# A change to a kernel

A Trainium2 kernel in raw Bass. Each change is traced through the code before it is run; then its result is given, and at the end why.

## The inputs

The reference program's inputs, by name, type and shape:

~~~text
x: float32 [4, 1024, 1024]
ctx_2048: float32 [4, 1024, 1024]
L0_xattn_w: float32 [1024]
L0_xattn_u: float32 [1024]
L0_ffn_router_w: float32 [8, 1024]
L0_ffn_w1: float32 [8, 1024, 256]
L0_ffn_w2: float32 [8, 256, 1024]
L0_ffn_w3: float32 [8, 1024, 256]
~~~

## The kernel

This version passes the check below. Parts that the changes do not touch are left out, as marked.

~~~python
from contextlib import ExitStack
import concourse.bass as bass
from concourse import mybir
ALU = mybir.AluOpType
ACT = mybir.ActivationFunctionType
AX_X = mybir.AxisListType.X
F32 = mybir.dt.float32
BF16 = mybir.dt.bfloat16
I32 = mybir.dt.int32
U32 = mybir.dt.uint32
P = 128
EPS = 1e-5
U_CAP = 50.0
DMA = 16
class Signal:
    def __init__(self, handle):
        self.handle, self.count = handle, 0
class Streams:
# ... lines 19 to 21 left out
    def put(self, engine, instruction, signal=None, by=1):
        self.lists[engine].append((instruction, signal, by))
        if signal is None:
            return None
        signal.count += by
        return signal, signal.count
    def wait(self, engine, *marks):
        for mark in marks:
            if mark is None:
                continue
            signal, value = mark
            if self.passed.get((engine, signal), 0) < value:
                self.passed[engine, signal] = value
                self.lists[engine].append((None, signal, value))
    def emit(self, name, engine):
        for instruction, signal, number in self.lists[name]:
            if instruction is None:
                engine.wait_ge(signal.handle, number)
                continue
            made = instruction(engine)
            if signal is not None:
                made.then_inc(signal.handle, number)
def wkv_moe(nc, x, ctx, decay, bonus, router, w1, w2, w3, out):
    B, T, D = x.shape
    E, _, FF = w1.shape
    TOPK = 2
    TOKENS = B * T
    UNIT = 512
    UT = UNIT // P
    UNITS = TOKENS // UNIT
    PER_ROW = T // UNIT
    J = D // P
    GROUPS = 2
    GT = TOKENS // GROUPS
    GTILES = GT // P
    GUNITS = UNITS // GROUPS
    SPARE = E - 1
    KT = GT * TOPK // P + SPARE
    REGION = GT // P + 1
    GREG = E * REGION + SPARE
    FC = FF // P
# ... lines 63 to 65 left out
    out_rows = out.rearrange("b t d -> (b t) d")
    sorted_x = nc.dram_tensor("sorted_x", [GROUPS * GREG * P, D], BF16, kind="Internal").ap()
    expert_y = [nc.dram_tensor(f"expert_y{g}", [KT * P, D], BF16, kind="Internal").ap() for g in range(GROUPS)]
    residual = nc.dram_tensor("residual", [TOKENS, D], F32, kind="Internal").ap()
    with ExitStack() as stack:
        def sb(name, shape, dt):
            return stack.enter_context(nc.sbuf_tensor(name, shape, dt))
        def sig(name):
            return Signal(stack.enter_context(nc.semaphore(name)))
        w13_sb = sb("w13_sb", [P, E * J * 2 * FF], BF16)
        w2_sb = sb("w2_sb", [P, E * FC * D], BF16)
        XUNITS, NSLOTS = 3, 6
        XSLOTS = XUNITS * UT
        x_sb = sb("x_sb", [P, (XUNITS - 1) * UT, D], F32)
        ek_odd = sb("ek_odd", [P, 2 * UT * D], F32)
# ... lines 81 to 85 left out
        xn_sb = sb("xn_sb", [P, NSLOTS, D], BF16)
        ek_even = w2_sb[:, :].bitcast(F32)
        ek_all = [b.rearrange("p (s i d) -> p s i d", s=2, i=UT) for b in (ek_even, ek_odd[:, :])]
        LATE = UT * D * 2 // (J * 2 * FF)
        x_third = w13_sb[:, (E - LATE) * J * 2 * FF:].bitcast(F32).rearrange("p (i d) -> p i d", i=UT)
        assert UNITS % XUNITS == XUNITS - 1
# ... lines 92 to 94 left out
        def x_tile(t):
            return x_unit(t // UT)[:, t % UT, :]
        ident = sb("ident", [P, P], F32)
        ident_b = sb("ident_b", [P, P], BF16)
# ... lines 99 to 116 left out
        top_f = sb("top_f", [P, TOPK, UT], F32)
        chosen = sb("chosen", [P, TOPK, UT, E], F32)
        mask_b = sb("mask_b", [P, UT, E], BF16)
        before_cnt = sb("before_cnt", [P, GTILES + 1, E], BF16)
        gap = sb("gap", [P, 3, UT], F32)
        place = sb("place", [P, UT, E], F32)
        picked = sb("picked", [P, TOPK, UT, E], F32)
        place_f = sb("place_f", [P, TOPK, UT], F32)
        iota_e = sb("iota_e", [P, E], F32)
        iota_p = sb("iota_p", [P, E], F32)
        weight_sb = sb("weight_sb", [P, TOKENS // P, TOPK], F32)
        place_i = sb("place_i", [P, TOKENS // P, TOPK], I32)
        expert_sb = sb("expert_sb", [P, TOKENS // P, TOPK], F32)
        pad_f = sb("pad_f", [P, E], F32)
        pad_i = sb("pad_i", [P, GROUPS, E], I32)
        cnt_sb = sb("cnt_sb", [P, GROUPS, E], F32)
        table_i = sb("table_i", [P, GROUPS, 2, KT], I32)
        region_row = sb("region_row", [P, GROUPS, E], F32)
        TAB = (GTILES + 2) * E + 2 * E + 3 * KT + 2 * KT * E + 2 * E + GTILES + (E + 1) * GTILES * TOPK
        tab = sb("tab", [P, TAB], F32)
        XS, YB, PICKS = 8, 4, NSLOTS // TOPK
        ek_b = ek_odd[:, :].bitcast(BF16)
# ... lines 139 to 147 stand in the diff
        res_slots += [scan_f[:, 0:D], scan_f[:, D:2 * D], x1t_sb[:, :, :].rearrange("p a b -> p (a b)"),
                      den_sb[:, 0:2, :].rearrange("p a b -> p (a b)")]
        CB = len(res_slots)
        bank = [stack.enter_context(nc.psum_tensor(f"bank{i}", [P, 512], F32)) for i in range(8)]
        ps_e, ps_b, ps_x, ps_v, ps_score, ps_small = bank[0], bank[1], bank[2:4], bank[4:6], bank[6], bank[7]
        s_const, s_setup_dma, s_setup_pe, s_setup_dve, s_setup_act = map(
            sig, ("s_const", "s_setup_dma", "s_setup_pe", "s_setup_dve", "s_setup_act"))
        s_x = [sig(f"s_x_in{i}") for i in range(XSLOTS)]
        s_v = [sig(f"s_v_in{i}") for i in range(2 * UT)]
        s_spill = [sig(f"s_spill{i}") for i in range(2)]
        s_stats, s_norm1, s_nmr1, s_exp, s_ev, s_ev_dve = map(
            sig, ("s_stats", "s_norm1", "s_nmr1", "s_exp", "s_ev", "s_ev_dve"))
        s_te, s_tv, s_tx, s_router, s_back = map(sig, ("s_te", "s_tv", "s_tx", "s_router", "s_back"))
        s_scan, s_den, s_num, s_log, s_inv, s_y, s_x1t, s_x1 = map(
            sig, ("s_scan", "s_den", "s_num", "s_log", "s_inv", "s_y", "s_x1t", "s_x1"))
        s_sum_xy, s_x1t_act = sig("s_sum_xy"), sig("s_x1t_act")
        s_route, s_norm2, s_nmr2, s_soft, s_xn, s_rank = map(
            sig, ("s_route", "s_norm2", "s_nmr2", "s_soft", "s_xn", "s_rank"))
        s_scatter = [sig(f"s_scatter{i}") for i in range(NSLOTS)]
        s_pad, s_zero, s_w13 = sig("s_pad"), sig("s_zero"), sig("s_w13")
        s_w2 = sig("s_w2")
        s_table, s_total = sig("s_table"), sig("s_total")
        s_xs = [sig(f"s_xs{i}") for i in range(XS)]
        s_h, s_silu, s_gate, s_ht, s_htc, s_yp, s_ya, s_yd = map(
            sig, ("s_h", "s_silu", "s_gate", "s_ht", "s_htc", "s_yp", "s_ya", "s_yd"))
        s_yout = [sig(f"s_yout{i}") for i in range(YB)]
        s_res = [sig(f"s_res{i}") for i in range(CB)]
        s_pick = [sig(f"s_pick{i}") for i in range(PICKS)]
        s_out = [sig(f"s_out{i}") for i in range(8)]
        s_sum = sig("s_sum")
        S = Streams(("sync", "gpsimd", "scalar", "vector", "tensor"))
        put, wait = S.put, S.wait
# ... lines 180 to 197 left out
        diagonal(ident_b, ALU.not_equal, 1.0)
# ... lines 199 to 205 left out
        put("scalar", lambda a: a.dma_start(den_sb[0:J, 0, 0:P], decay.rearrange("(j p) -> j p", p=P)),
            s_setup_dma, DMA)
        put("scalar", lambda a: a.dma_start(den_sb[J:2 * J, 0, 0:P], bonus.rearrange("(j p) -> j p", p=P)),
            s_setup_dma, DMA)
        small_in = put("scalar", lambda a: a.dma_start(router_rows, router[:, :]), s_setup_dma, DMA)
        wait("tensor", const, small_in)
        for j in range(J):
            put("tensor", lambda t, j=j: t.transpose(ps_small[:, j * E:(j + 1) * E],
                                                     router_rows[:, j * P:(j + 1) * P], ident[0:E, 0:E]))
        turned = put("tensor", lambda t: t.transpose(ps_b[:, 0:2 * J], rows, ident[0:2 * J, 0:2 * J]),
                     s_setup_pe)
        wait("vector", const, turned)
        router_in = put("vector", lambda v: v.tensor_copy(
            router_t[:, :, 0:E], ps_small[:, 0:J * E].rearrange("p (j e) -> p j e", j=J)), s_setup_dve)
        put("vector", lambda v: v.tensor_copy(
            chan[:, :, :], ps_b[:, 0:2 * J].rearrange("p (s j) -> p s j", s=2)), s_setup_dve)
        wait("vector", (s_setup_dve, s_setup_dve.count))
        put("vector", lambda v: v.tensor_scalar(chan_k[:, 2, :], chan[:, 1, :], 0.0, -1.0, ALU.max, ALU.mult),
# ... lines 224 to 233 left out
        for j in range(J):
            summed = put("tensor", lambda t, j=j: t.matmul(ps_small[:, 0:E], ones_f, router_t[:, j, 0:E],
# ... lines 236 to 238 left out
        router_summed = put("vector", lambda v: v.tensor_copy(router_sum[:, :], ps_small[:, 0:E]), s_setup_dve)
        wait("vector", chan_ready)
        for g in range(GROUPS):
            regions = put("gpsimd", lambda q, g=g: q.iota(
                region_row[:, g, :], pattern=[[REGION * P, E]], base=g * GREG * P, channel_multiplier=0,
# ... lines 244 to 246 left out
        zeroed = None
        for g in range(GROUPS):
            for t in range(SPARE):
                row = (g * GREG + E * REGION + t) * P
                zeroed = put("sync", lambda s, row=row: s.dma_start(sorted_x[row:row + P, :], xn_sb[:, 0, :]),
                             s_zero, DMA)
        w13 = w13_sb[:, :].rearrange("p (e c f) -> p e c f", e=E, c=J)
        w2v = w2_sb[:, :].rearrange("p (e c d) -> p e c d", e=E, c=FC)
        def load_w13(e, part):
            w = (w1, w3)[part]
            return put("gpsimd", lambda g: g.dma_start(
                w13[:, e, :, part * FF:(part + 1) * FF], w[e].rearrange("(c p) f -> p c f", p=P)), s_w13, DMA)
        def load_w2(e):
            return put("gpsimd", lambda g, e=e: g.dma_start(
                w2v[:, e, :, :], w2[e].rearrange("(c p) d -> p c d", p=P)), s_w2, DMA)
        x_in, v_in, stat, nrm, nmr, e_in, ev_in = {}, {}, {}, {}, {}, {}, {}
        te, tv, tx, den, num, inv, ym, x1t, x1m, routed_pe = {}, {}, {}, {}, {}, {}, {}, {}, {}, {}
        carried, scanned, added, spilled, squared, xn_m, scattered, copied_scores, route = (
            {}, {}, {}, {}, {}, {}, {}, {}, {})
        TENSOR_ADDS = (1, 2, 3, 6)
        N = UNITS * J
        def load_x(t):
            wait("sync", spilled.get(t // UT - XUNITS), xn_m.get(t - XSLOTS))
            x_in[t] = put("sync", lambda s: s.dma_start(x_tile(t), x_rows[t * P:(t + 1) * P, :]),
                          s_x[t % XSLOTS], DMA)
        def load_ctx(t):
            u, i = divmod(t, UT)
            wait("sync", tv.get((u - 2) * J + J - 1))
            v_in[t] = put("sync", lambda s: s.dma_start(ek_all[u % 2][:, 1, i, :], ctx_rows[t * P:(t + 1) * P, :]),
                          s_v[t % (2 * UT)], DMA)
        def first_norm(t):
            k = t % XSLOTS
            wait("vector", x_in[t], nmr.get(t - XSLOTS), nrm.get(t - XSLOTS))
            for h in range(2):
                mark = put("vector", lambda v, h=h: v.bn_stats(stats[:, t % 2, 6 * h:6 * h + 6],
                                                               x_tile(t)[:, h * 512:(h + 1) * 512]), s_stats)
            wait("vector", mark)
            stat[t] = put("vector", lambda v: v.bn_aggr(mv[:, k, :], stats[:, t % 2, :]), s_stats)
        def first_std(t):
            k = t % XSLOTS
            wait("scalar", stat[t], const, nmr.get(t - XSLOTS))
# ... lines 288 to 292 left out
            wait("gpsimd", nrm[t], e_in.get((t - XSLOTS, 1)))
            nmr[t] = put("gpsimd", lambda g: g.tensor_scalar(norm1[:, k, 2:3], mv[:, k, 0:1], norm1[:, k, 1:2],
                                                             -1.0, ALU.mult, ALU.mult), s_nmr1)
        def half(h):
            return slice(h * D // 2, (h + 1) * D // 2)
        def exponential(t, h):
            u, i, k = t // UT, t % UT, t % XSLOTS
            wait("scalar", nmr[t], tv.get((u - 2) * J + J - 1))
            e_in[t, h] = put("scalar", lambda a: a.activation(
                ek_all[u % 2][:, 0, i, half(h)], x_tile(t)[:, half(h)], ACT.Exp,
                bias=norm1[:, k, 2:3], scale=norm1[:, k, 1:2]), s_exp)
        def weigh_ctx(t, h, engine="gpsimd", signal=s_ev):
            u, i = divmod(t, UT)
            wait(engine, e_in[t, h], v_in[t])
            buf = ek_all[u % 2]
            ev_in[t, h] = put(engine, lambda g: g.tensor_tensor(
                buf[:, 1, i, half(h)], buf[:, 0, i, half(h)], buf[:, 1, i, half(h)], ALU.mult), signal)
        def turn(n):
            u, j = divmod(n, J)
            buf = ek_all[u % 2]
            for part, (dst, marks, free, done, s) in enumerate((
                    (ps_e, e_in, den.get(n - 1), te, s_te), (ps_v[n % 2], ev_in, num.get(n - 2), tv, s_tv))):
# ... lines 315 to 317 left out
                for i in range(UT):
                    done[n] = put("tensor", lambda t, i=i, dst=dst, part=part: t.transpose(
                        dst[:, i * P:(i + 1) * P], buf[:, part, i, j * P:(j + 1) * P], ident[:, :]),
                        s if i == UT - 1 else None)
        def turn_x(n):
            u, j = divmod(n, J)
            wait("tensor", x1t.get(n - 2))
            for i in range(UT):
                tx[n] = put("tensor", lambda t, i=i: t.matmul(
                    ps_x[n % 2][:, i * P:(i + 1) * P], x_unit(u)[:, i, j * P:(j + 1) * P], ident[:, :],
                    is_transpose=True, start=(i == 0), stop=(i == UT - 1 and not on_tensor(n)),
                    skip_group_check=True), s_tx if i == UT - 1 else None)
        def scan_exp(n):
# ... lines 331 to 333 left out
            scan(n, 0, ps_e, te[n])
        def scan(n, part, src, turned_m):
            j, first = n % J, (n // J) % PER_ROW == 0
            sums = scan_sb[:, n % 2, part, :]
            wait("vector", turned_m, carried.get(n))
# ... lines 339 to 343 left out
        def add_bonus(n, part, src, dst, signal):
            j = n % J
            wait("vector", scanned[n, part])
# ... lines 347 to 349 left out
        def make_den(n):
            wait("vector", ym.get(n - ND))
            den[n] = add_bonus(n, 0, ps_e, den_sb, s_den)
            scan(n, 1, ps_v[n % 2], tv[n])
        def make_num(n):
            wait("vector", added.get(n - ND))
# ... lines 356 to 367 left out
        def quotient(n):
            wait("gpsimd", inv[n], num[n])
# ... lines 370 to 373 left out
        def add_residual(n):
            wait("vector", tx[n], ym[n], routed_pe.get(n - 2), router_summed, summed)
            x1t[n] = added[n] = put("vector", lambda v: v.tensor_tensor(
                x1t_sb[:, n % 2, :], ps_x[n % 2][:, :], num_sb[:, n % ND, :], ALU.add), s_x1t)
        def accumulate(n):
            wait("tensor", ym[n])
# ... lines 380 to 382 left out
        def keep_sum(n):
            wait("scalar", added[n], routed_pe.get(n - 2), summed)
            x1t[n] = put("scalar", lambda a: a.activation(x1t_sb[:, n % 2, :], ps_x[n % 2][:, :], ACT.Copy),
                         s_x1t_act)
        def turn_back(n):
            u, j = divmod(n, J)
            wait("tensor", x1t[n], x1m.get(n - 1))
            if j == 0:
                wait("tensor", copied_scores.get(u - 1))
# ... lines 392 to 399 left out
        def keep_x1(n):
            u, j = divmod(n, J)
            wait("scalar", routed_pe[n])
# ... lines 403 to 405 left out
        def spill(u):
            wait("sync", x1m[u * J + J - 1])
# ... lines 408 to 410 left out
        def second_mean(u):
            wait("vector", routed_pe[u * J + J - 1], xn_m.get((u - 1) * UT + UT - 1))
            copied_scores[u] = put("vector", lambda v: v.tensor_copy(
                sc_sb[:, :, :], ps_score[:, 0:UT * R1].rearrange("p (i e) -> p i e", i=UT)), s_route)
            wait("vector", copied_scores[u])
            route["mean", u] = put("vector", lambda v: v.tensor_scalar(negmean[:, :], sc_sb[:, :, E], -1.0 / D,
                                                                       None, ALU.mult), s_route)
        def square(t):
            u, i = divmod(t, UT)
            wait("scalar", x1m[u * J + J - 1], route["mean", u], *scattered.get(t - NSLOTS, ()))
            if t < NSLOTS:
                wait("scalar", zeroed)
            squared[t] = put("scalar", lambda a: a.activation(
                xn_sb[:, t % NSLOTS, :], x_tile(t), ACT.Square, bias=negmean[:, i:i + 1],
                accum_out=sumsq[:, i:i + 1]), s_norm2)
        def second_std(u):
            wait("scalar", squared[u * UT + UT - 1], route.get(("soft", u - 1)))
            mark = put("scalar", lambda a: a.activation(norm2[:, 0, :], sumsq[:, :], ACT.Ln, scale=1.0 / D,
# ... lines 429 to 433 left out
            route["nmr", u] = put("vector", lambda v: v.tensor_tensor(norm2[:, 2, :], negmean[:, :], norm2[:, 1, :],
                                                                      ALU.mult), s_nmr2)
        def best_two(u):
            wait("vector", route["mean", u])
            for i in range(UT):
                mark = put("vector", lambda v, i=i: v.scalar_tensor_tensor(
                    out=score[:, i, :], in0=router_sum[:, :], scalar=negmean[:, i:i + 1],
                    in1=sc_sb[:, i, 0:E], op0=ALU.mult, op1=ALU.add), s_route)
# ... lines 442 to 449 left out
        def choices(u):
            wait("vector", route["best", u])
            mark = put("vector", lambda v: v.tensor_copy(
                top_f[:, :, :], top_i[:, :, 0:TOPK].rearrange("p i k -> p k i")), s_route)
# ... lines 454 to 456 left out
            for k in range(TOPK):
                mark = put("vector", lambda v, k=k: v.tensor_tensor(
                    chosen[:, k, :, :], iota_e[:, :].unsqueeze(1).to_broadcast([P, UT, E]),
                    top_f[:, k, :].unsqueeze(2).to_broadcast([P, UT, E]), ALU.is_equal), s_route)
            wait("vector", mark, route.get(("rank", u - 1)))
            mark = put("vector", lambda v: v.tensor_tensor(mask_b[:, :, :], chosen[:, 0, :, :], chosen[:, 1, :, :],
                                                           ALU.add), s_route)
            for i in range(UT):
                g = (u % GUNITS) * UT + i
                wait("vector", mark)
                if g == 0:
                    wait("vector", route.get(("total", u // GUNITS - 1)))
                mark = put("vector", lambda v, i=i, g=g: v.tensor_tensor(
                    before_cnt[:, g + 1, :], before_cnt[:, g, :], mask_b[:, i, :], ALU.add), s_route)
            route["mask", u] = mark
        def rank_tokens(u):
            wait("tensor", route["mask", u], route.get(("place", u - 1)), router_summed,
                 route.get(("counted", u // GUNITS - 1)))
            for i in range(UT):
                g = (u % GUNITS) * UT + i
                dst = ps_small[:, i * E:(i + 1) * E]
                put("tensor", lambda t, i=i, dst=dst: t.matmul(dst, before_b[:, :], mask_b[:, i, :],
                                                               start=True, stop=False, skip_group_check=True))
                route["rank", u] = put("tensor", lambda t, g=g, dst=dst: t.matmul(
                    dst, ones_b[:, :], before_cnt[:, g, :], start=False, stop=True, skip_group_check=True),
                    s_rank)
        def normed_row(t):
            u, i = divmod(t, UT)
            wait("scalar", route["nmr", u], squared[t])
            xn_m[t] = put("scalar", lambda a: a.activation(
                xn_sb[:, t % NSLOTS, :], x_tile(t), ACT.Identity, bias=norm2[:, 2, i:i + 1],
                scale=norm2[:, 1, i:i + 1]), s_xn)
        def score_gap(u):
            wait("vector", route["std", u])
            mark = put("vector", lambda v: v.tensor_tensor(gap[:, 0, :], top[:, :, 1], top[:, :, 0], ALU.subtract),
                       s_soft)
            wait("vector", mark)
            mark = put("vector", lambda v: v.tensor_tensor(gap[:, 0, :], gap[:, 0, :], norm2[:, 1, :], ALU.mult),
# ... lines 495 to 497 left out
        def places(u):
            g, t0 = u // GUNITS, u * UT
            wait("vector", route["rank", u])
            mark = put("vector", lambda v: v.tensor_tensor(
                place[:, :, :], ps_small[:, 0:UT * E].rearrange("p (i e) -> p i e", i=UT),
                region_row[:, g, :].unsqueeze(1).to_broadcast([P, UT, E]), ALU.add), s_route)
            route["place", u] = mark
            wait("vector", mark)
            for k in range(TOPK):
                mark = put("vector", lambda v, k=k: v.tensor_tensor(
                    picked[:, k, :, :], chosen[:, k, :, :], place[:, :, :], ALU.mult), s_route)
            wait("vector", mark)
            mark = put("vector", lambda v: v.tensor_reduce(
                place_f[:, :, :], picked[:, :, :, :].rearrange("p k i e -> p (k i) e"), AX_X, ALU.add), s_route)
            wait("vector", mark)
            route["rows", u] = put("vector", lambda v: v.tensor_copy(
                place_i[:, t0:t0 + UT, :], place_f[:, :, :].rearrange("p k i -> p i k")), s_route)
        def weights(u):
            t0 = u * UT
            wait("vector", route["exp", u])
            mark = put("vector", lambda v: v.tensor_scalar(gap[:, 2, :], gap[:, 1, :], 1.0, None, ALU.add), s_soft)
# ... lines 519 to 521 left out
            put("vector", lambda v: v.tensor_copy(weight_sb[:, t0:t0 + UT, 0], gap[:, 0, :]), s_soft)
            route["soft", u] = put("vector", lambda v: v.tensor_tensor(
                weight_sb[:, t0:t0 + UT, 1], gap[:, 0, :], gap[:, 1, :], ALU.mult), s_soft)
        def scatter(t, k):
            wait("gpsimd", route["rows", t // UT], xn_m[t])
            scattered[t] = (put("gpsimd", lambda q: q.indirect_dma_start(
                out=sorted_x, out_offset=bass.IndirectOffsetOnAxis(ap=place_i[:, t, k:k + 1], axis=0),
                in_=xn_sb[:, t % NSLOTS, :], in_offset=None), s_scatter[t % NSLOTS], DMA),)
        def count_group(g):
            u = (g + 1) * GUNITS - 1
            wait("tensor", route["place", u], route["mask", u])
            route["total", g] = put("tensor", lambda t: t.matmul(
                ps_small[:, 0:E], ones_b[:, :], before_cnt[:, GTILES, :], start=True, stop=True), s_total)
            wait("vector", route["total", g])
            route["counted", g] = put("vector", lambda v: v.tensor_copy(cnt_sb[:, g, :], ps_small[:, 0:E]), s_table)
            wait("vector", route["counted", g])
            mark = put("vector", lambda v: v.scalar_tensor_tensor(
                out=pad_f[:, :], in0=cnt_sb[:, g, :], scalar=float(g * GREG * P), in1=iota_p[:, :],
                op0=ALU.add, op1=ALU.add), s_table)
            wait("vector", mark)
            route["pad rows", g] = put("vector", lambda v: v.tensor_copy(pad_i[:, g, :], pad_f[:, :]), s_table)
        def pad_expert(g, e):
            t = (g + 1) * GTILES - 1
            wait("gpsimd", route["pad rows", g], xn_m[t])
            route["pad", g] = put("gpsimd", lambda q: q.indirect_dma_start(
                out=sorted_x, out_offset=bass.IndirectOffsetOnAxis(ap=pad_i[:, g, e:e + 1], axis=0),
                in_=xn_sb[:, t % NSLOTS, :], in_offset=None), s_pad, DMA)
            if e == E - 1:
                scattered[t] = scattered[t] + (route["pad", g],)
        def group_scattered(g):
            last = (g + 1) * GTILES
            return [scattered[t][0] for t in range(last - NSLOTS, last)]
        def table_steps(g):
# ... lines 555 to 563 left out
            steps, over, tiles, upto, one, kk, past, prod, row, exp_ = (
                space((M,)), space((E, M)), space((E,)), space((E,)), space((E,)), space((KT,)),
                space((KT, E)), space((KT, E)), space((KT,)), space((KT,)))
            C = GTILES * TOPK
# ... lines 568 to 570 left out
            def constants():
                wait("gpsimd", route.get(("table", g - 1)), route["counted", g])
# ... lines 573 to 575 left out
                made.append(put("gpsimd", lambda q: q.iota(kk, pattern=[[1, KT]], base=0, channel_multiplier=0,
                                                           allow_small_or_imprecise_dtypes=True), s_const))
            rows_i = place_i[:, g * GTILES:(g + 1) * GTILES, :].rearrange("p t k -> p (t k)")
            group_experts = expert_sb[:, g * GTILES:(g + 1) * GTILES, :].rearrange("p t k -> p (t k)")
            arithmetic = [
                lambda v: v.tensor_tensor(over, cnt_sb[:, g, :].unsqueeze(2).to_broadcast([P, E, M]),
                                          steps.unsqueeze(1).to_broadcast([P, E, M]), ALU.is_gt),
                lambda v: v.tensor_reduce(tiles, over, AX_X, ALU.add),
                lambda v: v.tensor_tensor_scan(out=upto, data0=one, data1=tiles, initial=0.0,
                                               op0=ALU.mult, op1=ALU.add),
                lambda v: v.tensor_tensor(past, kk.unsqueeze(2).to_broadcast([P, KT, E]),
                                          upto.unsqueeze(1).to_broadcast([P, KT, E]), ALU.is_ge),
                lambda v: v.tensor_reduce(exp_, past, AX_X, ALU.add),
                lambda v: v.tensor_tensor(move, upto, tiles, ALU.subtract),
                lambda v: v.scalar_tensor_tensor(out=move, in0=move, scalar=float(P), in1=region_row[:, g, :],
                                                 op0=ALU.mult, op1=ALU.subtract),
                lambda v: v.tensor_tensor(same, group_experts.unsqueeze(2).to_broadcast([P, C, E]),
                                          iota_e[:, :].unsqueeze(1).to_broadcast([P, C, E]), ALU.is_equal),
                lambda v: v.tensor_tensor(same, same, move.unsqueeze(1).to_broadcast([P, C, E]), ALU.mult),
                lambda v: v.tensor_reduce(shift, same, AX_X, ALU.add),
                lambda v: v.tensor_scalar(tiles, tiles, -1.0, float(REGION), ALU.mult, ALU.add),
                lambda v: v.tensor_tensor(prod, past, tiles.unsqueeze(1).to_broadcast([P, KT, E]), ALU.mult),
                lambda v: v.tensor_reduce(row, prod, AX_X, ALU.add),
                lambda v: v.tensor_tensor(row, row, kk, ALU.add),
                lambda v: v.tensor_scalar(table_i[:, g, 0, :], row, float(P), float(g * GREG * P),
                                          ALU.mult, ALU.add),
                lambda v: v.tensor_scalar(table_i[:, g, 1, :], exp_, float(E - 1), None, ALU.min)]
            def step(fn):
                wait("vector", made[0])
                route["table", g] = put("vector", fn, s_table)
                wait("vector", route["table", g])
            def shift_rows():
                wait("vector", *group_scattered(g))
# ... lines 609 to 614 stand in the diff
        PADS = {j: 1 for j in range(12, 12 + E)}
        def finish(u, j):
            t0 = u * UT
            if j == 4:
                if u < UNITS - 2:
                    spill(u)
                best_two(u)
            if j == 5:
                choices(u)
            if 3 <= j < 6:
                square(t0 + j - 3)
            if j == 6:
                rank_tokens(u)
                square(t0 + 3)
                second_std(u)
                score_gap(u)
                places(u)
            for i, at in enumerate(NORMED):
                if j == at:
                    normed_row(t0 + i)
            if j == 7:
                if u % GUNITS == GUNITS - 1:
                    count_group(u // GUNITS)
                weights(u)
            for _ in range(SCATTERS.get(j, 0)):
                i, k = divmod(dispatched.setdefault(("scatters", u), 0), TOPK)
                scatter(t0 + i, k)
                dispatched["scatters", u] += 1
            if u % GUNITS == GUNITS - 1:
                for _ in range(PADS.get(j, 0)):
                    pad_expert(u // GUNITS, dispatched.setdefault(("pads", u), 0))
                    dispatched["pads", u] += 1
# ... lines 647 to 659 left out
            load_ctx(t)
        for t in range(UT, 2 * UT):
            load_x(t)
        for t in range(UT, 2 * UT):
            load_ctx(t)
        for t in range(2 * UT, 3 * UT):
            load_x(t)
        for t in range(UT):
            first_norm(t)
            first_std(t)
            exponential(t, 0)
        for h in range(2):
            for t in range(UT):
                if h:
                    exponential(t, h)
                if t % 2 == 0 or h:
                    weigh_ctx(t, h)
                else:
# ... lines 678 to 683 stand in the diff
            if n < N:
                turn(n)
                scan_exp(n)
            if u >= 1 and j == 3:
                second_mean(u - 1)
            if 0 <= n - 1 < N:
                quotient(n - 1)
            if 0 <= n - 2 < N:
                accumulate(n - 2) if on_tensor(n - 2) else add_residual(n - 2)
            if 0 <= n - 1 < N:
                turn_x(n - 1)
            if 0 <= n - 4 < N:
                keep_x1(n - 4)
            if 0 <= n - 3 < N:
                turn_back(n - 3)
            if n < N:
                make_den(n)
            for age in range(1, 4):
                if u >= age:
                    finish(u - age, j + (age - 1) * J)
            if u + 1 < UNITS:
                prepare(u + 1, j)
            if 1 <= u < UNITS:
                prepare(u, j + J)
            if 0 <= n - 2 < N and on_tensor(n - 2):
                keep_sum(n - 2)
            if n < N:
                make_num(n)
                divide(n)
            for i, at in enumerate(NORMED):
                v = u + 2 - at // J
                if j == at % J and 3 <= v < UNITS:
                    load_x(v * UT + i)
            if j == 1 and 2 <= u + 1 < UNITS:
                for i in range(UT):
# ... lines 719 to 853 stand in the diff
            c, odd = divmod(m - KT - 3, 2)
            if c >= 0 and not odd and c < GTILES:
                pick(c)
            if c >= 1 and not odd and c - 1 < GTILES:
                add_rows(c - 1)
                load_residual(c - 1 + CB)
        for t in range(GTILES, TOKENS // P):
            pick(t)
            if t > GTILES:
                add_rows(t - 1)
                load_residual(t - 1 + CB)
        add_rows(TOKENS // P - 1)
        for s in (*s_out, *s_yout, *s_spill, *s_scatter, s_pad, s_zero):
            wait("sync", (s, s.count))
        block = stack.enter_context(nc.Block())
        block.sync(lambda e: S.emit("sync", e))
        block.gpsimd(lambda e: S.emit("gpsimd", e))
        block.scalar(lambda e: S.emit("scalar", e))
# ... lines 872 to 874 left out
def kernel(**inputs):
# ... lines 876 to 881 left out
    for name in _INS:
        a = _np.ascontiguousarray(inputs[name])
        arrays[f"in_{name}_dram"] = a
        args.append(nc.dram_tensor(f"in_{name}_dram", a.shape, _mybir.dt.from_np(a.dtype), kind="ExternalInput").ap())
# ... lines 886 to 889 left out
~~~

## The check

Each version is built for the chip and then run in the instruction-level simulator with its race detector on. The run must end, and the outputs must be finite and agree with the reference within bounds. A version can fail by a data race, a semaphore race, a deadlock, NaN or inf, wrong values, a read of memory that it has not written, or a refusal by the build. The simulator fills memory that was never written with NaN and refuses most reads of bytes that still belong to an earlier tile.

## Change 1, to the kernel above

~~~diff
--- before.py
+++ after.py
@@ -139,9 +139,8 @@
         xs_sb = ek_b[:, 0:XS * D].rearrange("p (s c t) -> p s c t", s=XS, c=J)
         y_sb = ek_b[:, XS * D:(XS + YB) * D].rearrange("p (s d) -> p s d", s=YB)
         num_b = num_sb[:, :, :].rearrange("p a b -> p (a b)").bitcast(BF16)
-        silu_sb = num_b[:, 0:2 * FF].rearrange("p (s f) -> p s f", s=2)
-        h_sb = num_b[:, 2 * FF:4 * FF].rearrange("p (s f) -> p s f", s=2)
-        ht_sb = num_b[:, 4 * FF:6 * FF].rearrange("p (s f) -> p s f", s=2)
+        silu_sb, h_sb, ht_sb = (num_b[:, i * 2 * FF:(i + 1) * 2 * FF].rearrange("p (s f) -> p s f", s=2)
+                                for i in (2, 3, 4))
         pick_sb = xn_sb.rearrange("p (s k) d -> p s k d", k=TOPK)
         scan_f = scan_sb[:, :, :, :].rearrange("p a b c -> p (a b c)")
         res_slots = [ek_odd[:, (XS + YB) * D // 2 + i * D:(XS + YB) * D // 2 + (i + 1) * D] for i in range(2)]
@@ -609,6 +608,115 @@
                 route["shifted", g] = put("vector", lambda v: v.tensor_tensor(rows_i, rows_i, shift, ALU.add),
                                           s_table)
             return [constants] + [lambda fn=fn: step(fn) for fn in arithmetic] + [shift_rows]
+        xs_in, hm, sm, gm, htm, htcm, ypm, yam, ydm, yout = {}, {}, {}, {}, {}, {}, {}, {}, {}, {}
+        W13_E, W2_E = J * 2 * FF, FC * D
+        KTS = KT * GROUPS
+        AHEAD = XS - 2
+        UP_BANKS, TURN_BANKS = (ps_e, ps_v[0]), (ps_v[1], ps_x[0])
+        DOWN_BANKS = (ps_b, ps_x[1]), (ps_score, ps_small)
+        ROUTED = 3
+        def down_banks(k):
+            return DOWN_BANKS[k % 2 if k >= ROUTED else 0]
+        def row_of(engine, k):
+            g, kk = divmod(k, KT)
+            return engine.value_load(table_i[0:1, g, 0, kk:kk + 1], min_val=0,
+                                     max_val=(GROUPS * GREG - 1) * P)
+        def load_sorted(k):
+            g = k // KT
+            wait("sync", route["table", g], route["pad", g], *group_scattered(g), zeroed, tv[N - 1], hm.get(k - XS))
+            xs_in[k] = put("sync", lambda s: s.dma_start_transpose(
+                out=xs_sb[:, k % XS, :, :], in_=sorted_x[bass.ds(row_of(s, k), P), :]), s_xs[k % XS], DMA)
+        expert_of = {}
+        def gate_up(k):
+            g, kk = divmod(k, KT)
+            wait("tensor", route["table", g], *weights_in, xs_in[k], num[N - 1], gm.get(k - 2))
+            for c in range(J):
+                def go(t, c=c):
+                    if c == 0:
+                        expert_of[k] = t.value_load(table_i[0:1, g, 1, kk:kk + 1], min_val=0, max_val=E - 1)
+                    return t.matmul(UP_BANKS[k % 2][:, :], xs_sb[:, k % XS, c, :],
+                                    w13_sb[:, bass.ds(expert_of[k] * W13_E + c * 2 * FF, 2 * FF)],
+                                    start=(c == 0), stop=(c == J - 1))
+                hm[k] = put("tensor", go, s_h if c == J - 1 else None)
+        def gate(k):
+            wait("scalar", hm[k], gm.get(k - 2), added[N - 3], added[N - 2])
+            sm[k] = put("scalar", lambda a: a.activation(silu_sb[:, k % 2, :], UP_BANKS[k % 2][:, 0:FF], ACT.Silu), s_silu)
+            wait("vector", sm[k], htm.get(k - 2))
+            gm[k] = put("vector", lambda v: v.tensor_tensor(h_sb[:, k % 2, :], silu_sb[:, k % 2, :],
+                                                            UP_BANKS[k % 2][:, FF:2 * FF], ALU.mult), s_gate)
+        def turn_h(k):
+            wait("tensor", gm[k], htcm.get(k - 2), x1t[N - 2])
+            dst = TURN_BANKS[k % 2][:, :].bitcast(BF16)
+            for c in range(FC):
+                htm[k] = put("tensor", lambda t, c=c: t.transpose(dst[:, c * P:(c + 1) * P],
+                                                                  h_sb[:, k % 2, c * P:(c + 1) * P], ident_b[:, :]),
+                             s_ht if c == FC - 1 else None)
+            wait("vector", htm[k], ypm.get(k - 2))
+            htcm[k] = put("vector", lambda v: v.tensor_copy(ht_sb[:, k % 2, :], dst[:, 0:FF]), s_htc)
+        def down(k):
+            banks, former = down_banks(k), k - 1 if k < ROUTED else k - 2
+            wait("tensor", htcm[k], x1m[N - 1], x1t[N - 1], yam.get(former), ydm.get(former))
+            if k == ROUTED:
+                wait("tensor", route["counted", GROUPS - 1], copied_scores[UNITS - 1])
+            for half in range(2):
+                for c in range(FC):
+                    ypm[k] = put("tensor", lambda t, half=half, c=c: t.matmul(
+                        banks[half][:, :], ht_sb[:, k % 2, c * P:(c + 1) * P],
+                        w2_sb[:, bass.ds(expert_of[k] * W2_E + c * D + half * 512, 512)],
+                        start=(c == 0), stop=(c == FC - 1)), s_yp if c == FC - 1 else None)
+            wait("scalar", ypm[k], yout.get(k - YB))
+            yam[k] = put("scalar", lambda a: a.activation(y_sb[:, k % YB, 0:512], banks[0][:, :],
+                                                          ACT.Copy), s_ya)
+            wait("vector", ypm[k], yout.get(k - YB))
+            ydm[k] = put("vector", lambda v: v.tensor_copy(y_sb[:, k % YB, 512:D], banks[1][:, :]), s_yd)
+        def store_rows(k):
+            wait("sync", yam[k], ydm[k])
+            yout[k] = put("sync", lambda s: s.dma_start(
+                expert_y[k // KT][k % KT * P:(k % KT + 1) * P, :], y_sb[:, k % YB, :]),
+                          s_yout[k % YB], DMA)
+        res_in, picks, sums_m, outs = {}, {}, {}, {}
+        KEPT = (UNITS - 2) * UT
+        def res_slot(t):
+            return res_slots[t % CB] if t < KEPT else x_tile(t)
+        def load_residual(t):
+            if t < KEPT:
+                wait("sync", num[N - 1], ym[N - 1], routed_pe[N - 1], *spilled.values(), outs.get(t - CB))
+                res_in[t] = put("sync", lambda s: s.dma_start(res_slot(t), residual[t * P:(t + 1) * P, :]),
+                                s_res[t % CB], DMA)
+        def pick(t):
+            g = t // GTILES
+            wait("gpsimd", *(yout[k] for k in range((g + 1) * KT - YB, (g + 1) * KT)), sums_m.get(t - PICKS),
+                 route["shifted", g])
+            if t < PICKS:
+                wait("gpsimd", *group_scattered(GROUPS - 1), route["pad", GROUPS - 1])
+            for k in range(TOPK):
+                picks[t] = put("gpsimd", lambda q, k=k: q.indirect_dma_start(
+                    out=pick_sb[:, t % PICKS, k, :], out_offset=None, in_=expert_y[g],
+                    in_offset=bass.IndirectOffsetOnAxis(ap=place_i[:, t, k:k + 1], axis=0)), s_pick[t % PICKS], DMA)
+        def add_rows(t):
+            wait("vector", picks[t], res_in.get(t))
+            if t == KEPT:
+                wait("vector", *(xn_m[t] for t in range(KEPT, TOKENS // P)))
+            for k in range(TOPK):
+                sums_m[t] = put("vector", lambda v, k=k: v.scalar_tensor_tensor(
+                    out=res_slot(t), in0=pick_sb[:, t % PICKS, k, :], scalar=weight_sb[:, t, k:k + 1],
+                    in1=res_slot(t), op0=ALU.mult, op1=ALU.add), s_sum)
+                wait("vector", sums_m[t])
+            wait("scalar", sums_m[t])
+            slot = t % CB if t < KEPT else CB + t % 2
+            outs[t] = put("scalar", lambda a: a.dma_start(out_rows[t * P:(t + 1) * P, :], res_slot(t)),
+                          s_out[slot], DMA)
+        def expert_step(m):
+            if m < KTS:
+                gate_up(m)
+                gate(m)
+            if 0 <= m - 1 < KTS:
+                turn_h(m - 1)
+            if 0 <= m - 2 < KTS:
+                down(m - 2)
+                store_rows(m - 2)
+            if m + AHEAD < KTS:
+                load_sorted(m + AHEAD)
         dispatched = {}
         NORMED = (7, 7, 8, 9)
         SCATTERS = {j: 1 for j in range(8, 16)}
@@ -678,6 +786,11 @@
                     weigh_ctx(t, h, "vector", s_ev_dve)
         late = [(e, part) for e in range(E - LATE) for part in range(2)]
         table = []
+        last_weights = [lambda e=e: load_w2(e) for e in range(3)]
+        last_weights += [lambda e=e, part=part: load_w13(e, part) for e in range(E - LATE, E) for part in range(2)]
+        last_weights += [lambda e=e: load_w2(e) for e in range(3, E)]
+        LATE_LOADS = (1, 2, 1, 2, 1, 2, 1, 2)
+        weights_in = []
         FLUSH = 4
         for n in range(N + FLUSH):
             u, j = divmod(n, J)
@@ -719,135 +832,31 @@
                     load_ctx((u + 1) * UT + i)
             if late and n >= 2:
                 load_w13(*late.pop(0))
-            if n == (GUNITS + 2) * J:
+            if u == UNITS - 1:
+                wait("gpsimd", tv[u * J - 1])
+                if j >= 2:
+                    wait("gpsimd", xn_m[(UNITS - 2) * UT - 1], spilled[UNITS - 3])
+                for _ in range(LATE_LOADS[j]):
+                    weights_in.append(last_weights.pop(0)())
+            if n == (GUNITS + 1) * J:
                 table = table_steps(0)
-            if n == (UNITS - 1) * J + 1:
-                wait("gpsimd", xn_m[(UNITS - 2) * UT - 1], spilled[UNITS - 3], tv[n - 2])
-            if u == UNITS - 1 and j in (1, 2):
-                w13_in = load_w13(E - LATE + j - 1, 0), load_w13(E - LATE + j - 1, 1)
-            if u == UNITS - 1 and 3 <= j < 3 + E // 2:
-                w2_in = load_w2(2 * (j - 3)), load_w2(2 * (j - 3) + 1)
-            for _ in range(3):
-                if table:
-                    table.pop(0)()
-        xs_in, hm, sm, gm, htm, htcm, ypm, yam, ydm, yout = {}, {}, {}, {}, {}, {}, {}, {}, {}, {}
-        W13_E, W2_E = J * 2 * FF, FC * D
-        KTS = KT * GROUPS
-        left_ek, left_e_v, left_x, left_back = tv[N - 1], num[N - 1], x1t[N - 1], x1m[N - 1]
-        left_num = added[N - 1], added[N - 2], added[N - 3]
-        def row_of(engine, k):
-            g, kk = divmod(k, KT)
-            return engine.value_load(table_i[0:1, g, 0, kk:kk + 1], min_val=0,
-                                     max_val=(GROUPS * GREG - 1) * P)
-        def load_sorted(k):
-            g = k // KT
-            wait("sync", route["table", g], route["pad", g], *group_scattered(g), zeroed, left_ek, hm.get(k - XS))
-            xs_in[k] = put("sync", lambda s: s.dma_start_transpose(
-                out=xs_sb[:, k % XS, :, :], in_=sorted_x[bass.ds(row_of(s, k), P), :]), s_xs[k % XS], DMA)
-        expert_of = {}
-        def gate_up(k):
-            g, kk = divmod(k, KT)
-            wait("tensor", route["table", g], *w13_in, xs_in[k], left_e_v, left_back if k else None, gm.get(k - 2))
-            for c in range(J):
-                def go(t, c=c):
-                    if c == 0:
-                        expert_of[k] = t.value_load(table_i[0:1, g, 1, kk:kk + 1], min_val=0, max_val=E - 1)
-                    return t.matmul(bank[k % 2][:, :], xs_sb[:, k % XS, c, :],
-                                    w13_sb[:, bass.ds(expert_of[k] * W13_E + c * 2 * FF, 2 * FF)],
-                                    start=(c == 0), stop=(c == J - 1))
-                hm[k] = put("tensor", go, s_h if c == J - 1 else None)
-        def gate(k):
-            wait("scalar", hm[k], gm.get(k - 2), *left_num)
-            sm[k] = put("scalar", lambda a: a.activation(silu_sb[:, k % 2, :], bank[k % 2][:, 0:FF], ACT.Silu), s_silu)
-            wait("vector", sm[k], htm.get(k - 2))
-            gm[k] = put("vector", lambda v: v.tensor_tensor(h_sb[:, k % 2, :], silu_sb[:, k % 2, :],
-                                                            bank[k % 2][:, FF:2 * FF], ALU.mult), s_gate)
-        def turn_h(k):
-            wait("tensor", gm[k], htcm.get(k - 2), left_x, x1t[N - 2])
-            dst = bank[2 + k % 2][:, :].bitcast(BF16)
-            for c in range(FC):
-                htm[k] = put("tensor", lambda t, c=c: t.transpose(dst[:, c * P:(c + 1) * P],
-                                                                  h_sb[:, k % 2, c * P:(c + 1) * P], ident_b[:, :]),
-                             s_ht if c == FC - 1 else None)
-            wait("vector", htm[k], ypm.get(k - 2))
-            htcm[k] = put("vector", lambda v: v.tensor_copy(ht_sb[:, k % 2, :], dst[:, 0:FF]), s_htc)
-        def down(k):
-            wait("tensor", htcm[k], *w2_in, yam.get(k - 2), ydm.get(k - 2))
-            if k == 1:
-                wait("tensor", route["counted", GROUPS - 1], copied_scores[UNITS - 1])
-            for half in range(2):
-                for c in range(FC):
-                    ypm[k] = put("tensor", lambda t, half=half, c=c: t.matmul(
-                        bank[4 + 2 * (k % 2) + half][:, :], ht_sb[:, k % 2, c * P:(c + 1) * P],
-                        w2_sb[:, bass.ds(expert_of[k] * W2_E + c * D + half * 512, 512)],
-                        start=(c == 0), stop=(c == FC - 1)), s_yp if c == FC - 1 else None)
-            wait("scalar", ypm[k], yout.get(k - YB))
-            yam[k] = put("scalar", lambda a: a.activation(y_sb[:, k % YB, 0:512], bank[4 + 2 * (k % 2)][:, :],
-                                                          ACT.Copy), s_ya)
-            wait("vector", ypm[k], yout.get(k - YB))
-            ydm[k] = put("vector", lambda v: v.tensor_copy(y_sb[:, k % YB, 512:D], bank[5 + 2 * (k % 2)][:, :]), s_yd)
-        def store_rows(k):
-            wait("sync", yam[k], ydm[k])
-            yout[k] = put("sync", lambda s: s.dma_start(
-                expert_y[k // KT][k % KT * P:(k % KT + 1) * P, :], y_sb[:, k % YB, :]),
-                          s_yout[k % YB], DMA)
-        res_in, picks, sums_m, outs = {}, {}, {}, {}
-        KEPT = (UNITS - 2) * UT
-        def res_slot(t):
-            return res_slots[t % CB] if t < KEPT else x_tile(t)
-        def load_residual(t):
-            if t < KEPT:
-                wait("sync", num[N - 1], ym[N - 1], routed_pe[N - 1], *spilled.values(), outs.get(t - CB))
-                res_in[t] = put("sync", lambda s: s.dma_start(res_slot(t), residual[t * P:(t + 1) * P, :]),
-                                s_res[t % CB], DMA)
-        def pick(t):
-            g = t // GTILES
-            wait("gpsimd", *(yout[k] for k in range((g + 1) * KT - YB, (g + 1) * KT)), sums_m.get(t - PICKS),
-                 route["shifted", g])
-            if t < PICKS:
-                wait("gpsimd", *group_scattered(GROUPS - 1), route["pad", GROUPS - 1])
-            for k in range(TOPK):
-                picks[t] = put("gpsimd", lambda q, k=k: q.indirect_dma_start(
-                    out=pick_sb[:, t % PICKS, k, :], out_offset=None, in_=expert_y[g],
-                    in_offset=bass.IndirectOffsetOnAxis(ap=place_i[:, t, k:k + 1], axis=0)), s_pick[t % PICKS], DMA)
-        def add_rows(t):
-            wait("vector", picks[t], res_in.get(t))
-            if t == KEPT:
-                wait("vector", *(xn_m[t] for t in range(KEPT, TOKENS // P)))
-            for k in range(TOPK):
-                sums_m[t] = put("vector", lambda v, k=k: v.scalar_tensor_tensor(
-                    out=res_slot(t), in0=pick_sb[:, t % PICKS, k, :], scalar=weight_sb[:, t, k:k + 1],
-                    in1=res_slot(t), op0=ALU.mult, op1=ALU.add), s_sum)
-                wait("vector", sums_m[t])
-            wait("scalar", sums_m[t])
-            slot = t % CB if t < KEPT else CB + t % 2
-            outs[t] = put("scalar", lambda a: a.dma_start(out_rows[t * P:(t + 1) * P, :], res_slot(t)),
-                          s_out[slot], DMA)
-        AHEAD = XS - 2
-        last = UNITS - 1
-        for k in range(AHEAD):
-            load_sorted(k)
-        first_table = KT // 2
-        for m in range(KTS + 3):
-            if m < KTS:
-                gate_up(m)
-            for j in (2 * m + FLUSH, 2 * m + 1 + FLUSH):
-                finish(last - 1, j + J)
-                finish(last, j)
-            if m == first_table:
+            if table:
+                table.pop(0)()
+            if n == N:
+                for k in range(AHEAD):
+                    load_sorted(k)
+            if n > N:
+                expert_step(n - N - 1)
+        for m in range(FLUSH - 1, KTS + 3):
+            for j in (2 * m - FLUSH + 2, 2 * m - FLUSH + 3):
+                finish(UNITS - 2, j + J)
+                finish(UNITS - 1, j)
+            if m == KT // 2:
                 table = table_steps(GROUPS - 1)
             if table:
                 table.pop(0)()
                 table.pop(0)() if table else None
-            if m < KTS:
-                gate(m)
-            if 0 <= m - 1 < KTS:
-                turn_h(m - 1)
-            if 0 <= m - 2 < KTS:
-                down(m - 2)
-                store_rows(m - 2)
-            if m + AHEAD < KTS:
-                load_sorted(m + AHEAD)
+            expert_step(m)
             if m == KT - 2:
                 for t in range(CB):
                     load_residual(t)
~~~

### Trace

1. The diff, hunk by hunk.
 - Hunk 1: `silu_sb, h_sb, ht_sb` move from blocks 0, 1, 2 of `num_b` to blocks 2, 3, 4, each 2*FF bf16 wide.
 - Hunk 2: the expert functions move ahead of the main loop. `UP_BANKS`, `TURN_BANKS` and `DOWN_BANKS` replace `bank[k % 2]` and so on. The waits `left_*`, `w13_in` and `w2_in` are replaced, and `expert_step` is new.
 - Hunk 3: `last_weights`, `LATE_LOADS` and `weights_in` are added.
 - Hunk 4: late loads are respread over the last unit, group 0's table starts at `(GUNITS + 1) * J` with one step per trip, the first `load_sorted` calls run at `n == N`, `expert_step(0..2)` runs in the flush trips, and the tail loop starts at m = 3.

2. Shapes. `[:, 512]` halves in bn_stats give D = 1024 and J = 8. A 2*FF-wide matmul output in one bank fits FF = 256. LATE = 4*1024*2/(8*512) = 2. The list `last_weights` has 3 + 2*LATE + (E-3) entries; with E = 8 that is 12, and `LATE_LOADS` sums to 12. UNITS is even and UNITS % 3 = 2; 8 is taken, so N = 64 and GUNITS = 4.

3. Hunk 1: who still holds the blocks? A `num_sb` slot is 512 fp32, or 1024 bf16. Blocks 2 and 3 are slot 1, and block 4 is the first half of slot 2. The declaration of ND is left out; the old wait on three `added` marks fits ND = 3, so 3072 elements exist and block 4 ends at 2560. Slots at the end: 63%3 = 0, 62%3 = 2, 61%3 = 1. So slot 1 belongs to N-3 and slot 2 to N-2, and `gate` waits `added[N - 3], added[N - 2]` on scalar. Slot 0 (N-1) is untouched, so dropping `added[N-1]` is sound. h is written on vector after `sm[k]`, and ht after `htm[k]`; both chain from that scalar wait.

4. Are all marks recorded when used? `gate_up(0)` is traced at n = N+1: `num[N-1]` came at n = N-1. `gate(0)` needs `added[N-2]`, set by `add_residual(N-2)` at n = N. `turn_h(0)` at N+2 needs `x1t[N-2]`, set by `add_residual` at n = N. `down(0)` at N+3 needs `x1m[N-1]`, from `keep_x1(n-4)` earlier in that same trip, and `x1t[N-1]`, from N+1. No KeyError arises.

5. Up banks. `ps_e` and `ps_v[0]`: could a reader remain? `ps_v[0]` was last read for N-2 and `ps_e` for N-1. `num[N-1]` is issued on vector after both, and the Trainium skill states that the VectorE queue is strict FIFO; s_num also counts past `num[N-2]`. From k = 2, `gm.get(k-2)` guards reuse. Closed.

6. k even uses `ps_v[1]`, last read by `num[N-1]`, which the tensor queue has already waited on in `gate_up`. k odd uses `ps_x[0]`, last used for N-2: the vector read whose mark is `x1t[N - 2]`, waited on. The bf16 view has 1024 columns and FF = 256 are used. Closed.

7. Down banks, by hand:
 - k = 0, 1, 2 use (`ps_b`, `ps_x[1]`), with former = -1, 0, 1.
 - k = 3 uses (`ps_score`, `ps_small`), former 1, with the extra wait on `counted` and `copied_scores`.
 - k = 4 returns to set 0, former 2, which is its last user.
 - k = 5 uses set 1, former 3.
 
 `ps_b` is released by `x1m[N - 1]` and `ps_x[1]` by `x1t[N - 1]`. For k = 3, traced at m = 5, `counted` for group 1 must exist: the tail has j = 2m-2 and 2m-1, so j = 7 falls at m = 4. `copied_scores[7]` is traced at n = N+3. `rank_tokens` and `count_group`, the last visible writers of `ps_small`, precede `counted`. This closes.

8. Does the tail continue the finishing schedule? The flush covers j = 0..3 of the last unit and 8..11 of the one before. m = 3 gives j = 4, 5 and 12, 13. Nothing is skipped or repeated, and `expert_step(3)` follows 0..2.

9. Late loads. j = 0 loads w2 expert 0 and j = 1 loads experts 1 and 2. They overwrite `ek_even`, last read by unit 6; the wait is `tv[u * J - 1]` = tv[55], recorded at n = 55, and tensor completes in order, so the e-part turns are covered. Do any w13 loads reach `x_third` early? The first is popped at j = 2, where `xn_m[23]` (traced at n = 57) and `spilled[5]` are waited on before any pop. Units 2 and 5 use that third slot, so unit 5 is its last holder. Closed.

10. Do intermediate waits on a shared DMA semaphore matter? `*weights_in` asks for s_w2 at 16, 32, ... 128 and for s_w13 up to its final count. The Trainium skill warns that two DMAs in flight on one semaphore can satisfy a lower count early. Nothing runs between these waits, and the list ends with the full total on both semaphores, so no data is read on a partial count. The checked kernel already asked for next-to-last counts this way (`*w13_in` held two marks, 240 and 256). That leaves a small doubt about the detector and none about the data. `down` drops `w2_in`, but `gate_up` on the same tensor queue has already taken it.

11. Group 0's table. `count_group(0)` runs at finish(3, 7), n = 39, and the table starts at n = 40. Constants, 16 arithmetic steps and `shift_rows` make 18 pops, n = 40..57. Scatters for unit 3 end at n = 47, before `shift_rows`, which waits on `group_scattered`. Pads end at finish(3, 19), n = 51. All precede `load_sorted` at n = 64. The scratch lines of `table_steps` are left out and unchanged.

12. Does `load_sorted` at n = N overwrite live `ek_odd`? It waits on `tv[N - 1]`, unit 7's final turn. k = 8, issued in `expert_step(2)`, waits on `hm[0]`. `y_sb` shares `ek_odd`, and its writers follow `ypm`, which is later on tensor than those turns.

13. Deadlock? Every `wait` takes a mark already returned by an earlier `put`, so trace order is a legal serial order for all five queues. The tensor queue stalls in `gate_up(0)` before `turn_back(N-1)`, but its inputs (weights, xs) depend only on earlier-traced work. No cycle forms.

14. Group 1 and the tail. Its table starts at m = 19 and ends by m = 27, and the first group 1 load is at m = 33 for KT = 39. Pads end near m = 10. Residual slots do not include `num_sb`, and their loads come at m = 37 under the same waits.

15. Weighing. The riskiest new access is `down(0..2)` into `ps_b` and `ps_x[1]` while routing still holds `ps_small`; `x1m[N - 1]`, `x1t[N - 1]` and the `former` rule close it. The moved scratch is closed by `added[N - 3], added[N - 2]`. What remains is the shared-semaphore intermediate waits and the unseen ND. The forecast is a pass.

Verdict before the run: it passes the check (chance of passing: 85 in 100).

### Result

The version failed with a semaphore race.

~~~text
SemaphoreRace: PE (I-8216) waits for semaphore $162 s_w13 >= 224, which can be met by Pool (I-2276) (incremented it to 224) and also by Pool (I-2284) (incremented it to 256): on hardware the wait may pass after either.
~~~

## Trying a fix

PE's `s_w13 >= 224` can be met by the Pool load that raises it to 224 or by the one that raises it to 256. `last_weights` holds four late `load_w13` calls, which put marks 208, 224, 240 and 256 on that one semaphore. `weights_in.append(...)` keeps them all, and `gate_up` expands them into separate PE waits. The last load waits neither for PE to pass 224 nor for the earlier loads to finish, so its engine increments can fill the lower count. The trace's step 10 dismissed this because the total is waited on later; each wait must still be sound. The eight `load_w2` marks, 16 to 128, are waited on one by one in the same way. A repair must wait once per semaphore, on the full count; `gate_up` is where both totals are known.

~~~diff
--- before.py
+++ after.py
@@ -630,5 +630,6 @@
         def gate_up(k):
             g, kk = divmod(k, KT)
-            wait("tensor", route["table", g], *weights_in, xs_in[k], num[N - 1], gm.get(k - 2))
+            wait("tensor", route["table", g], (s_w13, s_w13.count), (s_w2, s_w2.count), xs_in[k], num[N - 1],
+                 gm.get(k - 2))
             for c in range(J):
                 def go(t, c=c):
@@ -791,5 +792,4 @@
         last_weights += [lambda e=e: load_w2(e) for e in range(3, E)]
         LATE_LOADS = (1, 2, 1, 2, 1, 2, 1, 2)
-        weights_in = []
         FLUSH = 4
         for n in range(N + FLUSH):
@@ -838,5 +838,5 @@
                     wait("gpsimd", xn_m[(UNITS - 2) * UT - 1], spilled[UNITS - 3])
                 for _ in range(LATE_LOADS[j]):
-                    weights_in.append(last_weights.pop(0)())
+                    last_weights.pop(0)()
             if n == (GUNITS + 1) * J:
                 table = table_steps(0)
~~~

All sixteen w13 loads and eight w2 loads are traced before `gate_up(0)`, so the new waits ask for 256 and 128. No later load adds to either semaphore, and neither total can be met without every load. The old list already ended at these counts, so no new dependency or deadlock arises. `down` stays covered by the same tensor queue. The remaining risk is a second fault hidden behind this one, in the early expert steps or left-out lines. Chance of passing: 83 in 100.

The patched version passed the check.

The run confirms that waiting once per semaphore on the full count removes the reported race and that no second fault lay behind it in the check; the patched version was not run on a chip. It adds no order, since PE already waited for both totals before its first expert matmul. That the `s_w2` waits would have failed by themselves is not shown: no run tested them alone. The word "must" above is too strong: by the rule below, holding each load until the earlier ones have finished, or giving each load its own semaphore, would also do; neither was run.

## Why change 1 failed

By the rule for a wait on at least a count, an uncounted increment is safe when it is ordered after the wait or after the increments counted; for `s_w13 >= 224` the one to 256 is neither. Before the change, `w13_in` kept just its last two marks; why its lower one was accepted is not settled.

A chip would likely not be harmed (not run): no matmul stands between the partial waits and the full ones. So the patch quiets the check: PE's first expert matmul starts after the same two totals with it and without it.

The trace in hindsight. Step 10 went wrong. It listed the intermediate waits, cited the warning that DMAs sharing a semaphore can meet a lower count early, and then closed on "no data is read on a partial count". That answers the question of data, while the check also fails a version for "a semaphore race", which needs no wrong data. The step left "a small doubt about the detector", and step 15 forecast a pass anyway.

It also leaned on the passing kernel's `*w13_in`, a list of two marks, where the new one holds four for `s_w13`. A pass with two does not carry over to four.

The check's "a semaphore race" and the warning that step 10 cited, with `weights_in.append(last_weights.pop(0)())` and `*weights_in`, pointed to the fault before the run.

To carry over. When a change collects the marks of several DMAs in flight on one semaphore and waits on each, test each count for an increment that it leaves out and that is ordered neither after the wait nor after the increments counted, even if a later wait on the full count protects the data.
